# A change to a kernel

A Trainium2 kernel in raw Bass. Each change is traced through the code before it is run; then its result is given, and at the end why.

## The inputs

The reference program's inputs, by name, type and shape:

~~~text
x: float32 [128, 32, 256]
ctx_1024: float32 [128, 257, 256]
L0_xattn_Wq: float32 [256, 256]
L0_xattn_bq: float32 [256]
L0_xattn_Wk: float32 [256, 256]
L0_xattn_bk: float32 [256]
L0_xattn_Wv: float32 [256, 256]
L0_xattn_bv: float32 [256]
L0_xattn_Wo: float32 [256, 256]
L0_xattn_bo: float32 [256]
L0_attn_w_Q: float32 [256, 256]
L0_attn_w_K: float32 [256, 256]
L0_attn_w_V: float32 [256, 256]
L0_ffn_router_w: float32 [8, 256]
L0_ffn_w_gate: float32 [8, 512, 256]
L0_ffn_w_up: float32 [8, 512, 256]
L0_ffn_w_down: float32 [8, 256, 512]
L1_xattn_Wq: float32 [256, 256]
L1_xattn_Wo: float32 [256, 256]
L1_attn_W_qkv: float32 [256, 3072]
L1_attn_W_out: float32 [1024, 256]
L1_ffn_weight: float32 [256, 256]
~~~

## The kernel

This version passes the check below. Parts that the changes do not touch are left out, as marked.

~~~python
from contextlib import ExitStack
import numpy as np
import concourse.bass as bass
from concourse import mybir
F32 = mybir.dt.float32
F32R = mybir.dt.float32r
BF16 = mybir.dt.bfloat16
U32 = mybir.dt.uint32
I32 = mybir.dt.int32
ALU = mybir.AluOpType
ACT = mybir.ActivationFunctionType
AX_X = mybir.AxisListType.X
P = 128
B, T, D = 128, 32, 256
S = 257
S_EVEN = S + 1
KD = D // P
H = 16
BPG = P // T
G = B * T // P
GPS = 4
SB = -(-S // 32)
SP = SB * 32
SG = G // GPS
BPS = BPG * GPS
HPH = H // KD
XD = D // H
HG = 4
E, HID = 8, 512
# ... lines 30 to 32 left out
N_SPLIT = E * 2 * KD
N_TILES = 2 * B * T // P + E - 1
E_FIRST, E_SECOND = 3, 5
CHUNK, ROUTE_STEPS = 16, 13
READY = B - 25
D1 = 64
F1 = H * D1
QK, W_TILES = 2 * F1 // P, 3
LN_EPS = 1e-5
NEG_INF = -1e9
TABLES = {"ident": P, "pair_scale": 2, "causal": T, "cos": T, "sin": T, "ones": P, "below": P,
          "minus_half": GPS, "count": P, "from_end": 1}
# ... lines 45 to 50 stand in the diff
        self.sem, self.name, self.by = stack.enter_context(nc.semaphore(name)), name, by
        self.events = list(events)
        self.value = {e: by * (n + 1) for n, e in enumerate(self.events)}
        self.raised = 0
    def at(self, *event):
        assert self.events[self.raised] == event, (self.name, self.events[self.raised], event)
        self.raised += 1
        return self.sem, self.by
class Engine:
    def __init__(self, do):
        self.do, self.seen = do, {}
    def wait_ge(self, count, *event):
        value = count.value[event]
        if self.seen.get(count.name, 0) < value:
            self.do.wait_ge(count.sem, value)
            self.seen[count.name] = value
class Ring:
    def __init__(self, tiles):
        self.tiles, self.n, self.emptied, self.holds = tiles, 0, [None] * len(tiles), {}
    def take(self, what, count, *event):
        slot = self.n % len(self.tiles)
        self.n += 1
        before, self.emptied[slot] = self.emptied[slot], (count, *event)
        self.holds[what] = self.tiles[slot]
        return self.tiles[slot], before
    def __getitem__(self, what):
        return self.holds[what]
# ... lines 78 to 84 left out
class Signals:
    def __init__(self, nc, stack):
        def count(name, events, by=1):
            return Count(nc, stack, name, events, by)
# ... lines 89 to 95 left out
        self.w_in = {}
        for tag, names in (("x0", "kvqo"), ("s0", "qkv"), ("moe", ("router",)), ("x1", "qo"),
                           ("s1", ("qkv0", "qkv1", "qkv2", "out"))):
# ... lines 99 to 105 stand in the diff
        self.norms = {"x0": norms, "s0": norms, "x1": norms, "s1": norms, "moe": NormSignals(count, "ln_moe", ("moe",))}
        self.xT_hi, self.xT_lo = (count("xT_" + n, grid(("x0", "x1", "s1"), s, k)) for n in ("hi", "lo"))
# ... lines 108 to 111 left out
        self.k_ps, self.k = count("k_ps", between((b, k), (s, k))), count("k", between((b, k), (s, k)))
        self.v_ps = count("v_ps", grid(b, k) + grid(("s0",), s, k))
        self.v = count("v", between((b, k), (s, k)))
        self.score, self.neg_max, self.exp = count("score", cross(b)), count("neg_max", cross(b, range(2))), count("exp", cross(b, h))
# ... lines 116 to 151 left out
        self.r_qkv_ps = count("r_qkv_ps", [event for n in range(1 - GPS, G) for event in [
            *[("qk", m) for m in range((n + GPS - 1) * GPS, (n + GPS) * GPS) if m in blocks], *[("v", n, c) for c in half if n >= 0]]])
# ... lines 154 to 166 left out
def grid(*ranges):
    out = [()]
    for r in ranges:
        out = [(*head, x) for head in out for x in r]
    return out
# ... lines 172 to 175 left out
def split_product(pe, out, lhs, rhs, pieces):
    steps = []
    for k in range(pieces):
        (lh, ll), (rh, rl) = lhs(k), rhs(k)
        steps += [(lh, rh), (lh, rl), (ll, rh)]
    for n, (a, b) in enumerate(steps):
        last = pe.do.matmul(out, a, b, start=n == 0, stop=n == len(steps) - 1)
    return last
class Split:
    def __init__(self, nc, stack, name, shape, tiles=None):
        self.hi, self.lo = tiles or [stack.enter_context(nc.sbuf_tensor(f"{name}_{part}", shape, F32R)) for part in ("hi", "lo")]
    def pair(self, at):
        return at(self.hi), at(self.lo)
class Weight(Split):
    def __init__(self, nc, stack, s, tag, name, dram, stages, tiles=None):
# ... lines 191 to 196 stand in the diff
        for i, stage in enumerate(self.stages):
            sp.do.dma_start(stage[:, 0:self.columns], self.dram[:, i * self.columns:(i + 1) * self.columns]).then_inc(
                *self.s.w_in[self.tag, self.name].at(i))
    def split_hi(self, act, *some):
        for i, stage in enumerate(self.stages):
            if some and i not in some:
                continue
# ... lines 204 to 222 stand in the diff
    def __init__(self, nc, stack, s, tag, X, consts, dest, buffers=1, on_act=False, tiles=None, held=1):
        self.s, self.tag, self.X, self.consts, self.dest, self.held = s, tag, X, consts, dest, held
        self.c, self.on_act = s.norms[tag], on_act
        t = tiles or (lambda n, shape: stack.enter_context(nc.sbuf_tensor(f"ln_{n}_{tag}", shape, F32)))
# ... lines 227 to 237 left out
    def take_stats(self, dve, i, j):
        c, tag, own = self.c, self.tag, self.own(i)
        dve.do.bn_stats(self.stats[:, j, :], self.X[:, GPS * i + j, :]).then_inc(*c.stats.at(tag, i, j))
        dve.wait_ge(c.stats, tag, i, j)
        dve.do.bn_aggr(self.mv[:, own.start + j, :], self.stats[:, j, :]).then_inc(*c.aggr.at(tag, i, j))
        if j == GPS - 1:
            dve.wait_ge(c.aggr, tag, i, j)
            if self.on_act and i >= self.held:
                dve.wait_ge(c.xn if self.held > 1 else c.shift, tag, i - self.held)
            dve.do.tensor_scalar(self.var[:, own], self.mv[:, own, 1], LN_EPS, None, ALU.add).then_inc(*c.var.at(tag, i))
            if self.on_act:
                dve.do.tensor_scalar(self.minus_mean[:, own], self.mv[:, own, 0], -1.0, None, ALU.mult).then_inc(*c.mean.at(tag, i))
    def root(self, pool, i):
        c, tag, own = self.c, self.tag, self.own(i)
        pool.wait_ge(c.var, tag, i)
        if self.on_act and i >= self.held:
            pool.wait_ge(c.xn, tag, i - self.held)
        pool.do.tensor_tensor(self.rstd[:, own], self.var[:, own], self.consts["minus_half"][:, :], ALU.pow).then_inc(*c.rstd.at(tag, i))
        if self.on_act:
            pool.wait_ge(c.rstd, tag, i)
            pool.wait_ge(c.mean, tag, i)
            pool.do.tensor_tensor(self.shift[:, own], self.minus_mean[:, own], self.rstd[:, own], ALU.mult).then_inc(*c.shift.at(tag, i))
    def scale(self, dve, i):
        c, tag, first = self.c, self.tag, self.own(i).start
        dve.wait_ge(c.rstd, tag, i)
        if i >= len(self.xn):
            dve.wait_ge(c.T, tag, i - len(self.xn), KD - 1)
        for j in range(GPS):
            n = first + j
            ins = dve.do.tensor_scalar(self.rows(i)[:, j, :], self.X[:, GPS * i + j, :], self.mv[:, n, 0:1],
                                       self.rstd[:, n:n + 1], ALU.subtract, ALU.mult)
        ins.then_inc(*c.xn.at(tag, i))
    def scale_on_act(self, act, i, some=range(GPS)):
        c, tag, first = self.c, self.tag, self.own(i).start
        act.wait_ge(c.shift, tag, i)
        if i >= len(self.xn):
            act.wait_ge(c.T, tag, i - len(self.xn), KD - 1)
        for j in some:
            n = first + j
            ins = act.do.activation(self.rows(i)[:, j, :], self.X[:, GPS * i + j, :], ACT.Identity, bias=self.shift[:, n:n + 1],
                                    scale=self.rstd[:, n:n + 1])
        if some[-1] == GPS - 1:
            ins.then_inc(*c.xn.at(tag, i))
# ... lines 281 to 288 left out
        bank, emptied = ring.take(("xT", i, k), self.s.xT_lo, self.tag, i, k)
        self.turn_to(pe, i, k, bank, emptied)
    def at(self, t, i, k):
        return t[:, k, :] if t.shape[2] == GPS * P else t[:, k, i * GPS * P:(i + 1) * GPS * P]
# ... lines 293 to 300 left out
        dve.do.tensor_tensor(self.at(dest.lo, i, k), ring["xT", i, k][:, :], self.at(dest.hi, i, k).bitcast(F32),
                             ALU.subtract).then_inc(*self.s.xT_lo.at(self.tag, i, k))
    def await_turned(self, pe, i):
        pe.wait_ge(self.s.xT_hi, self.tag, i, KD - 1)
        pe.wait_ge(self.s.xT_lo, self.tag, i, KD - 1)
class Gates:
# ... lines 307 to 311 left out
    def allocate(self, nc, stack):
        self.whole = stack.enter_context(nc.sbuf_tensor("gate_whole", [P, HID], F32))
        self.hi = stack.enter_context(nc.sbuf_tensor("gate_hi", [P, HID], F32R))
# ... lines 315 to 317 left out
    def load(self, sp, p):
        e, k = divmod(p, 2 * KD)
        if p:
            sp.wait_ge(self.s.gate_left, p - 1, "lo")
        sp.do.dma_start(self.whole[:, :], self.experts[e][:, k * HID:(k + 1) * HID]).then_inc(*self.s.gate_in.at(p))
# ... lines 323 to 327 left out
    def split_lo(self, pool, p):
        pool.wait_ge(self.s.w_hi, "gate", p)
        pool.do.tensor_tensor(self.whole[:, :].bitcast(F32R), self.whole[:, :], self.hi[:, :].bitcast(F32), ALU.subtract).then_inc(
            *self.s.gate_lo.at(p))
    def leave(self, sp, p):
        e, k = divmod(p, 2 * KD)
        at = (KD * e + k % KD) * HID
# ... lines 335 to 346 left out
class Ready:
    END = 229344
    def __init__(self, nc, s, X, consts, mats):
# ... lines 350 to 355 left out
        def part(at, size, k):
            return tile[:, at:at + size].rearrange("p (k c) -> p k c", k=k)
# ... lines 358 to 361 left out
        self.ln = LayerNorm(nc, None, s, "s0", X, consts, None, 0, on_act=True, tiles=small, held=SG - 1)
        self.ln.xn.append(part(0, GPS * D, GPS))
        self.w = {"q": part(GPS * D, w, KD), "k": part(GPS * D + w, w, KD), "v": part(ctx, w, KD)}
        self.xT = part(ctx + w, KD * GPS * P, KD)
    def load(self, sp, names):
        for n in names:
            sp.do.dma_start(self.w[n], self.mats[n]).then_inc(*self.s.w_in["s0", n].at(0))
    def turn(self, pe, k, banks):
        bank, emptied = banks.take(("ready", k), self.s.t_xT, 0, k)
        self.ln.turn_to(pe, 0, k, bank, emptied)
    def keep_turned(self, act, k, banks):
        act.wait_ge(self.ln.c.T, "s0", 0, k)
        act.do.activation(self.xT[:, k, :], banks["ready", k][:, :], ACT.Copy).then_inc(*self.s.t_xT.at(0, k))
class Opening:
    EARLY = 3
    def __init__(self, nc):
# ... lines 378 to 381 left out
        self.w_in = nc.alloc_sbuf_tensor_at("w_in_first", [P, KD * D], F32, offset=self.offset + (2 * ctx + y + 6 * wide) * 4)
# ... lines 383 to 387 left out
        pieces = [split[:, i * wide:(i + 1) * wide].rearrange("p (k s) -> p k s", k=KD) for i in range(6)]
        self.ctxT = [Split(nc, None, None, None, pieces[2 * i:2 * i + 2]) for i in range(3)]
        self.stages = [loaded[:, i:i + F1] for i in (2 * ctx, 2 * ctx + F1, 0, F1, 2 * F1, 3 * F1)]
    def allocate(self, nc, stack, s, X, consts, mats):
# ... lines 392 to 401 stand in the diff
        sp.do.dma_start(self.w_in[:, :], w.rearrange("p a b -> p (a b)")).then_inc(*s.w_in["x1", "q"].at(0))
        for b in range(self.EARLY):
            sp.do.dma_start(self.ctx_in[0][:, b, :, :], ctx[0][:, b, :, :]).then_inc(*s.ctx_in[b % BPG].at("x1", b))
        for n in range(3):
            sp.wait_ge(s.y_left[n], max(t for t in range(N_TILES) if t % 3 == n))
        for n in range(2):
            sp.do.dma_start(self.y_in[:, n, :, :], y_out.rearrange("(n i g p) d -> n i p g d", n=2, i=SG, p=P)[n, 0]).then_inc(
                *s.y_in.at(0, n))
class CrossAttention:
    def __init__(self, nc, stack, s, tag, X, ctx, consts, mats, biases, first, share=None, y_out=None, x_left=None, gates=None, opening=None, ready=None):
# ... lines 412 to 415 left out
        def sb(name, shape, dt=F32):
            return stack.enter_context(nc.sbuf_tensor(f"{name}_{tag}", shape, dt))
        def split(name, shape):
            return Split(nc, stack, f"{name}_{tag}", shape)
        self.opening, self.ready = opening, ready
        self.xT = opening.xT if opening else split("xT", [P, KD, GPS * P])
        self.ln = LayerNorm(nc, stack, s, tag, X, consts, self.xT, on_act=bool(opening))
# ... lines 423 to 438 left out
        self.w = {n: Weight(nc, stack, s, tag, n, mats[n], [opening.w_in if opening else sb(f"w_in_{n}", [P, KD * D])])
# ... lines 440 to 443 left out
        self.bq = sb("bq", [P, KD, 2]) if biases else None
# ... lines 445 to 451 stand in the diff
    def sync(self, sp):
# ... lines 453 to 484 left out
        def load_y(i, some=("x", 0, 1)):
# ... lines 486 to 516 left out
        for i in range(B + 1):
# ... lines 518 to 531 left out
            if self.gates:
                piece = self.gates.step(i, 0)
                if piece is not None:
                    self.gates.load(sp, piece)
                piece = self.gates.step(i, 2)
                if piece is not None:
                    self.gates.leave(sp, piece)
            if self.ready and i in (B - 6, B - 2):
                sp.wait_ge(s.ctx_hi, tag, i + 1)
                sp.wait_ge(s.ctx_lo, tag, i + 1)
                self.ready.load(sp, "qk" if i == B - 6 else "v")
# ... lines 543 to 550 stand in the diff
            bank, emptied = banks.take(("q", n, m), s.q, tag, n, m, 1)
            self.ln.await_turned(pe, n)
            if emptied:
                pe.wait_ge(*emptied)
            w["q"].await_split(pe)
            split_product(pe, bank[:, :], lambda k: w["q"].part(k, m * P, (m + 1) * P),
                          lambda k: self.xT.pair(lambda t: t[:, k, :]), KD).then_inc(*s.q_ps.at(tag, n, m))
        def project_k(b, m):
# ... lines 559 to 562 left out
            w["k"].await_split(pe)
            if emptied:
                pe.wait_ge(*emptied)
            split_product(pe, bank[:, 0:S_EVEN], lambda k: w["k"].part(k, m * P, (m + 1) * P),
                          lambda k: self.ctxT[b % 3].pair(lambda t: t[:, k, 0:S_EVEN]), KD).then_inc(*s.k_ps.at(tag, b, m))
        def project_v(b, j):
# ... lines 569 to 572 left out
            w["v"].await_split(pe)
            if emptied:
                pe.wait_ge(*emptied)
            split_product(pe, bank[:, 0:S_EVEN], lambda k: w["v"].part(k, j * P, (j + 1) * P),
                          lambda k: self.ctxT[b % 3].pair(lambda t: t[:, k, 0:S_EVEN]), KD).then_inc(*s.v_ps.at(b, j))
# ... lines 578 to 605 left out
        def project_out(a):
            out = [banks.take(("o", 2 * a + c), s.x_out, tag, 2 * a + c) for c in range(2)]
            pe.wait_ge(s.attn, tag, 4 * a + 3)
            pe.wait_ge(s.w_in[tag, "o"], 0)
# ... lines 610 to 629 left out
        for i in range(B + self.lag + 4):
# ... lines 631 to 633 left out
            if 0 <= i - self.lag < B:
                weigh_v(i - self.lag)
# ... lines 636 to 641 stand in the diff
                        project_v(i + 2, half)
                for m in range(KD):
                    project_k(i + 2, m)
# ... lines 645 to 650 stand in the diff
                self.ln.turn(pe, n, j - 8, banks)
            if self.opening and n == SG and j in (8, 9):
# ... lines 653 to 657 left out
    def scalar(self, act):
        s, tag, banks = self.s, self.tag, self.banks
        def q(n, m):
# ... lines 661 to 665 left out
            for x in range(2):
                act.do.activation(self.q[n % 2][:, m, :, x, :], banks["q", n, m][:, :].rearrange("p (s q) -> p s q", q=T),
                                  ACT.Identity, bias=self.bq[:, m, x:x + 1] if self.biases else 0.0,
                                  scale=self.consts["pair_scale"][:, x:x + 1]).then_inc(*s.q.at(tag, n, m, x))
        def ctx_hi(b):
            g, j = b // BPG, b % BPG
            act.wait_ge(s.ctx_in[b % BPG], tag, b)
            if b >= 3:
                act.wait_ge(s.k_ps, tag, b - 3, KD - 1)
            act.do.activation(self.ctxT[b % 3].hi[:, :, 0:S], self.ctx_in[g % 2][:, j, :, :], ACT.Copy).then_inc(
# ... lines 676 to 714 left out
        for piece in range(KD):
# ... lines 716 to 719 left out
        for i in range(B + self.lag + 4):
# ... lines 721 to 728 left out
            if self.gates:
                piece = self.gates.step(i, 1)
                if piece is not None:
                    self.gates.split_hi(act, piece)
            if i + 2 < B:
# ... lines 734 to 739 stand in the diff
            if self.opening and n == SG and j in (8, 9):
                act.wait_ge(s.q_ps, tag, SG - 1, KD - 1)
                self.opening.ln.keep_hi(act, 0, j - 8, banks)
# ... lines 743 to 748 stand in the diff
            if n < SG and j in (12, 13):
                q(n, j - 12)
    def vector(self, dve):
        s, tag, banks = self.s, self.tag, self.banks
        def find_max(b, half):
            dve.wait_ge(s.score, tag, b)
            if b >= 2:
                dve.wait_ge(s.exp, tag, b - 2, HG - 1)
            r = slice(2 * half, 2 * half + 2)
            dve.do.tensor_reduce(self.neg_max[b % 2][:, r], self.ps[:, r, 0:S], AX_X, ALU.max, negate=True).then_inc(
# ... lines 759 to 774 left out
        def turn_prob(b):
            dve.wait_ge(s.exp, tag, b, HG - 1)
# ... lines 777 to 846 left out
        for piece in range(KD):
            self.ln.keep_lo(dve, 0, piece, banks)
        for i in range(B + self.lag + 4):
# ... lines 850 to 873 left out
            if self.opening and (i == 4 or j == 12 and n + 1 < SG):
                ahead = 1 if i == 4 else n + 1
                dve.wait_ge(s.y_added, ahead)
                for group in range(GPS):
                    self.ln.take_stats(dve, ahead, group)
# ... lines 879 to 881 left out
            if self.opening and n == SG:
# ... lines 883 to 896 stand in the diff
                self.ready.ln.scale(dve, 0)
            if self.ready and 0 <= i - READY < (SG - 1) * GPS:
                group, of = divmod(i - READY, GPS)
                dve.wait_ge(s.x_bias, tag, i - READY)
                self.ready.ln.take_stats(dve, group, of)
# ... lines 902 to 907 left out
    def gpsimd(self, pool):
        s, tag = self.s, self.tag
        def ctx_lo(b):
            g, j = b // BPG, b % BPG
            pool.wait_ge(s.ctx_in[b % BPG], tag, b)
            if b >= 3:
                pool.wait_ge(s.k_ps, tag, b - 3, KD - 1)
            pool.wait_ge(s.ctx_hi, tag, b)
            pool.do.tensor_tensor(self.ctxT[b % 3].lo[:, :, 0:S], self.ctx_in[g % 2][:, j, :, :],
                                  self.ctxT[b % 3].hi[:, :, 0:S].bitcast(F32), ALU.subtract).then_inc(*s.ctx_lo.at(tag, b))
# ... lines 918 to 942 left out
        for i in range(B + self.lag + 4):
# ... lines 944 to 946 left out
            if self.gates:
                piece = self.gates.step(i, 1)
                if piece is not None:
                    self.gates.split_lo(pool, piece)
            if not self.opening and n < SG and j == 5:
# ... lines 952 to 959 stand in the diff
                add_y(1, j)
# ... lines 961 to 972 left out
class SelfSoftmax:
    def __init__(self, s, order, tiles, score, scale, bound):
        self.s, self.order, self.t, self.score, self.scale, self.bound = s, order, tiles, score, scale, bound
# ... lines 976 to 979 left out
    def scores(self, pe, g, q_k):
# ... lines 981 to 987 left out
        ins.then_inc(*s.s_score.at("s1", g))
# ... lines 989 to 1047 left out
        at, self.free = self.free, self.free + -(-int(np.prod(shape[1:])) * 4 // 32) * 32
# ... lines 1049 to 1055 left out
        self.ln, self.w = ready.ln, ready.w
        self.ln.xn.append(sb("ln_xn1", [P, GPS, D]))
        self.xT = [ready.xT, sb("xT1", [P, KD, GPS * P])]
# ... lines 1059 to 1066 left out
        self.ps = stack.enter_context(nc.psum_tensor("ps_score_s0", [P, HG, 512], F32))
# ... lines 1068 to 1082 left out
        bank, emptied = banks.take(("xT", i, k), self.s.t_xT, i, k)
# ... lines 1084 to 1089 left out
    def project(self, pe, i, name, m, banks):
        bank, emptied = banks.take((name, i, m), self.s.t_kept[name], "s0", i, m)
        pe.wait_ge(self.s.t_xT, i, KD - 1)
        pe.wait_ge(self.s.w_in["s0", name], 0)
        if emptied:
            pe.wait_ge(*emptied)
        for k in range(KD):
            ins = pe.do.matmul(bank[:, :], self.w[name][:, k, m * P:(m + 1) * P], self.xT[i % 2][:, k, :], start=k == 0, stop=k == KD - 1)
        ins.then_inc(*self.s.t_ps[name].at("s0", i, m))
# ... lines 1099 to 1189 left out
        self.ln = LayerNorm(nc, stack, s, "moe", X, consts, None, 2, on_act=True)
        self.xT = [sb(f"xT{i}", [P, KD, GPS * P]) for i in range(2)]
# ... lines 1192 to 1194 left out
    def load(self, sp):
        sp.wait_ge(self.s.v_zero, "s0")
        sp.do.dma_start(self.router[:, :, 0:E], self.mats["router"]).then_inc(*self.s.w_in["moe", "router"].at(0))
# ... lines 1198 to 1204 left out
    def scale(self, act, i):
        if i >= 2:
            act.wait_ge(self.s.xn_left[i % 2], i - 2, "xn")
        self.ln.scale_on_act(act, i)
    def turn(self, pe, i, k, banks):
        bank, emptied = banks.take(("rows", i, k), self.s.m_xT, i, k)
# ... lines 1211 to 1218 left out
        bank, emptied = banks.take(("logit", i), s.route, i, 0)
# ... lines 1220 to 1289 left out
    def count(self, pe, i, banks):
        bank, emptied = banks.take(("count", i), self.s.plan, "placed", i)
        pe.wait_ge(self.s.route, i, ROUTE_STEPS - 1)
        if emptied:
            pe.wait_ge(*emptied)
        out = bank[:, 0:(GPS + 1) * E]
        for d in range(GPS + 1):
            ins = pe.do.matmul(out, (self.ones if d else self.below)[:, :],
                               self.both[:, i, GPS - d:2 * GPS + 1 - d, :].rearrange("p g e -> p (g e)"), start=d == 0, stop=d == GPS)
        ins.then_inc(*self.s.counted.at(i))
# ... lines 1300 to 1316 left out
        self.banks = Ring([stack.enter_context(nc.psum_tensor(f"ps_{i}_s0", [P, 512], F32)) for i in range(2)])
# ... lines 1318 to 1330 left out
        for g, now, j, after, rows, routed in self.steps():
# ... lines 1332 to 1348 left out
        a, router, banks = self.self, self.router, self.banks
# ... lines 1350 to 1352 left out
        for g, now, j, after, rows, routed in self.steps():
# ... lines 1354 to 1377 left out
        a, router, banks = self.self, self.router, self.banks
# ... lines 1379 to 1383 left out
        for g, now, j, after, rows, routed in self.steps():
# ... lines 1385 to 1404 left out
        a, router, banks = self.self, self.router, self.banks
# ... lines 1406 to 1412 left out
        for g, now, j, after, rows, routed in self.steps():
# ... lines 1414 to 1448 left out
        for g, now, j, after, rows, routed in self.steps():
# ... lines 1450 to 1455 left out
class Experts:
    def __init__(self, nc, stack, s, X, consts, gates, routed, places, w, xn_out, y_out, load_next):
# ... lines 1458 to 1464 left out
        self.w, self.gate_hi = w.tile, stack.enter_context(nc.sbuf_tensor("w_hi_moe", [P, E * W_GATE], F32R))
# ... lines 1466 to 1470 left out
        self.pair, self.over = sb("pair", [P, N_TILES]), sb("over", [P, N_TILES])
        self.to_pair, self.from_token = sb("to_pair", [P, N_TILES], U32), sb("from_token", [P, N_TILES], U32)
        self.x_in = [sb(f"x_in{i}", [P, D]) for i in range(4)]
        with ExitStack() as planning:
            def scratch(name, shape, dt=F32):
                return planning.enter_context(nc.sbuf_tensor(f"{name}_moe", shape, dt))
# ... lines 1477 to 1487 left out
        self.banks = Ring([ps(str(i)) for i in range(4)])
# ... lines 1489 to 1492 left out
        s, banks = self.s, self.banks
# ... lines 1494 to 1571 left out
        s, banks = self.s, self.banks
# ... lines 1573 to 1600 left out
        s, banks = self.s, self.banks
# ... lines 1602 to 1609 left out
            dve.do.tensor_scalar(self.ends[1][:, E:], total, 1.0 / P, (P / 2 - 0.5) / P, ALU.mult, ALU.add).then_inc(*s.plan.at("tiles"))
            dve.wait_ge(s.plan, "tiles")
# ... lines 1612 to 1637 left out
            tiles = self.consts["count"][0:1, 0:N_TILES].unsqueeze(2).to_broadcast([1, N_TILES, E])
# ... lines 1639 to 1665 left out
            dve.do.tensor_tensor(self.pair[:, :], self.over[:, :], code[:, 0:N_TILES], ALU.subtract).then_inc(*s.plan.at("pair"))
# ... lines 1667 to 1674 left out
        dve.do.tensor_copy(self.numbers[:, :], self.consts["count"][:, :]).then_inc(*s.plan.at("zero"))
# ... lines 1676 to 1730 left out
class BitLinear:
    def __init__(self, nc, stack, s, X, consts, weight, banks, out):
        self.s, self.X, self.consts, self.weight, self.banks, self.out = s, X, consts, weight, banks, out
# ... lines 1734 to 1737 left out
        self.wscale, self.inv_scale = sb("scale", [P, 1]), sb("inv_scale", [P, 1])
        self.wq = sb("wq", [P, KD * D], BF16)
# ... lines 1740 to 1744 left out
    def load(self, sp):
        sp.do.dma_start(self.w32[:, :], self.weight.rearrange("p a b -> p (a b)")).then_inc(*self.s.bit_w_in.at())
# ... lines 1747 to 1750 left out
        bank, emptied = self.banks.take("bit_w", self.s.bit_w, 1)
# ... lines 1752 to 1771 left out
    def take_stats(self, dve, g):
        s = self.s
        dve.wait_ge(s.s_x1, g)
        dve.do.bn_stats(self.stats[:, g, :], self.X[:, g, :]).then_inc(*s.bit_stats.at(g))
        dve.wait_ge(s.bit_stats, g)
        dve.do.bn_aggr(self.mv[:, g, :], self.stats[:, g, :]).then_inc(*s.bit_aggr.at(g))
        if g % GPS == GPS - 1:
            sg = slice(g - GPS + 1, g + 1)
            dve.wait_ge(s.bit_aggr, g)
            dve.do.tensor_scalar(self.minus_mean[:, sg], self.mv[:, sg, 0], -1.0, None, ALU.mult)
            dve.do.tensor_scalar(self.var[:, sg], self.mv[:, sg, 1], LN_EPS, None, ALU.add).then_inc(*s.bit_var.at(g // GPS))
    def root(self, pool, i):
        sg = slice(i * GPS, (i + 1) * GPS)
        pool.wait_ge(self.s.bit_var, i)
        pool.do.tensor_tensor(self.rstd[:, sg], self.var[:, sg], self.consts["minus_half"][:, :], ALU.pow).then_inc(
            *self.s.bit_rstd.at(i, "rstd"))
        pool.wait_ge(self.s.bit_rstd, i, "rstd")
        pool.do.tensor_tensor(self.shift[:, sg], self.minus_mean[:, sg], self.rstd[:, sg], ALU.mult).then_inc(
            *self.s.bit_rstd.at(i, "shift"))
    def scale_on_act(self, act, i):
        s, xn = self.s, self.xn[i % 2]
        act.wait_ge(s.bit_rstd, i, "shift")
        if i >= 2:
            act.wait_ge(s.bit_T, (i - 1) * GPS - 1)
        for j in range(GPS):
            g = i * GPS + j
            ins = act.do.activation(xn[:, j, :], self.X[:, g, :], ACT.Identity, bias=self.shift[:, g:g + 1],
                                    scale=self.rstd[:, g:g + 1])
        ins.then_inc(*s.bit_xn.at(i))
# ... lines 1801 to 1822 left out
        bank, emptied = self.banks.take(("z", g), self.s.bit_zT, g)
# ... lines 1824 to 1836 left out
        bank, emptied = self.banks.take(("bit_y", g), self.s.bit_x, g)
# ... lines 1838 to 1848 left out
        dve.do.scalar_tensor_tensor(out=self.X[:, g, :], in0=self.banks["bit_y", g][:, 0:D], scalar=self.back[:, g:g + 1],
                                    in1=self.X[:, g, :], op0=ALU.mult, op1=ALU.add).then_inc(*self.s.bit_x.at(g))
class SelfAttention1:
    def __init__(self, nc, stack, s, X, consts, mats, out, opening):
        self.s, self.X, self.consts = s, X, consts
        tag = self.tag = "s1"
        def sb(name, shape, dt=F32):
            return stack.enter_context(nc.sbuf_tensor(f"{name}_{tag}", shape, dt))
        self.xT = [opening.xT, Split(nc, stack, f"xT1_{tag}", [P, KD, GPS * P])]
        self.ln = opening.ln
# ... lines 1859 to 1861 left out
        self.v = opening.stages[0:2]
        self.t = softmax_tiles(sb, [opening.stages[i][:, c:c + H * T] for i in (4, 5) for c in (0, H * T)])
        attnT = nc.alloc_sbuf_tensor_at("attnT_s1", [P, 2 * F1], F32R, offset=opening.offset)
        self.attnT = Split(nc, None, None, None, [attnT[:, i * F1:(i + 1) * F1] for i in range(2)])
# ... lines 1866 to 1872 stand in the diff
        self.bit = BitLinear(nc, stack, s, X, consts, mats["bit"], self.banks, out)
        flat = lambda a: a[:, :, :].rearrange("p a b -> p (a b)")
        self.wqkv = [opening.wq, *opening.wkv]
        for i in (1, 2):
            self.wqkv[i].hi, self.wqkv[i].lo = [stack.enter_context(nc.sbuf_tensor(f"w_qkv{i}_s1_{part}", [P, KD * F1], F32R))
                                                for part in ("hi", "lo")]
        self.wout = Weight(nc, stack, s, tag, "out", mats["out"], [flat(a) for a in self.bit.xn])
# ... lines 1880 to 1883 left out
    def cell(self, m):
        n, part, a = m // QK, m % QK // GPS, m % GPS
        return self.cells[:, a * GPS:(a + 1) * GPS, part, :] if n % 2 else self.cells[:, a * GPS + part, :, :]
    def cell_of(self, g, m):
        n, of, part, a = g // GPS, g % GPS, m // GPS, m % GPS
# ... lines 1889 to 1891 left out
    def steps(self):
        for g in range(1 - GPS, G + 2 + 2 * GPS):
            n, part = divmod(g + GPS - 1, GPS)
            done, jd = divmod(g - GPS - 2, GPS)
# ... lines 1896 to 1901 stand in the diff
            for m in self.blocks(g):
# ... lines 1903 to 1908 left out
            if 0 <= last < G and last % GPS == GPS - 1:
                self.bit.store(sp, last // GPS)
        sp.wait_ge(s.stored, SG - 1)
    def tensor(self, pe):
        s, tag, banks = self.s, self.tag, self.banks
# ... lines 1914 to 1919 stand in the diff
            self.wqkv[i].await_split(pe)
            split_product(pe, bank[:, :], lambda k: self.wqkv[i].part(k, c * P, (c + 1) * P),
                          lambda k: self.xT[n % 2].pair(lambda a: a[:, k, :]), KD).then_inc(*s.r_qkv_ps.at("qk", m))
        def project_v(g, c):
            n, j = g // GPS, g % GPS
            bank, emptied = banks.take(("v", g, c), s.s_v, tag, g, c)
            self.ln.await_turned(pe, n)
            if emptied:
                pe.wait_ge(*emptied)
            self.wqkv[2].await_split(pe)
            split_product(pe, bank[:, :], lambda k: self.xT[n % 2].pair(lambda a: a[:, k, j * P:(j + 1) * P]),
                          lambda k: self.wqkv[2].part(k, c * 512, (c + 1) * 512), KD).then_inc(*s.r_qkv_ps.at("v", g, c))
# ... lines 1932 to 1934 left out
        def project_out(g):
# ... lines 1936 to 1940 left out
            self.wout.await_split(pe)
            split_product(pe, bank[:, 0:D], lambda k: self.attnT.pair(lambda a: a[:, k * P:(k + 1) * P]),
                          lambda k: self.wout.part(k, 0, D), F1 // P).then_inc(*s.a_o_ps.at(g))
        for g, now, before, out, n, part, done, jd, last in self.steps():
# ... lines 1945 to 1970 left out
    def scalar(self, act):
        s, tag, banks = self.s, self.tag, self.banks
        def prepare(i):
            for k in range(KD):
                if i >= 2:
                    act.wait_ge(s.r_qkv_ps, "v", (i - 1) * GPS - 1, self.NB - 1)
                self.ln.keep_hi(act, i, k, banks, self.xT[i % 2])
        def keep_v(g, c):
            act.wait_ge(s.r_qkv_ps, "v", g, c)
# ... lines 1980 to 1983 left out
        def attn_hi(g, c):
# ... lines 1985 to 1987 left out
            act.do.activation(self.attn_part(self.attnT.hi, c), self.out_part(c), ACT.Copy).then_inc(*s.a_hi.at(g, c))
        for w in self.wqkv[1:]:
            w.split_hi(act)
        for g, now, before, out, n, part, done, jd, last in self.steps():
# ... lines 1992 to 2003 left out
            if n < SG and part == 3:
# ... lines 2005 to 2011 stand in the diff
        def prepare(i):
            for k in range(KD):
                if i >= 2:
                    dve.wait_ge(s.r_qkv_ps, "v", (i - 1) * GPS - 1, self.NB - 1)
                self.ln.keep_lo(dve, i, k, banks, self.xT[i % 2])
        def rotate(m):
            by_batch = lambda a: a.rearrange("p (n q) -> p n q", q=T)
            n, part, bank = m // QK, m % QK // GPS, banks["qk", m]
            dve.wait_ge(s.r_qkv_ps, "qk", m)
            if n:
                dve.wait_ge(s.s_score, tag, (n - 1) * GPS + part)
# ... lines 2023 to 2029 left out
        def attn_lo(g, c):
            dve.wait_ge(s.s_pv, tag, g)
            if g:
                dve.wait_ge(s.a_o_ps, g - 1)
# ... lines 2034 to 2043 stand in the diff
            if before:
# ... lines 2045 to 2058 stand in the diff
                self.bit.quantise(dve, done)
            if 0 <= done < SG and jd == 2:
                self.bit.round_z(dve, done)
            if n < SG and part == 3:
# ... lines 2063 to 2069 left out
            if 0 <= last < G:
                self.bit.add(dve, last)
    def gpsimd(self, pool):
        s = self.s
        def rotate(m):
            e, cell = m % W_TILES, self.cell(m)
# ... lines 2076 to 2085 stand in the diff
def build(nc, a, out):
    with ExitStack() as stack:
        def sb(name, shape):
            return stack.enter_context(nc.sbuf_tensor(name, shape, F32))
# ... lines 2090 to 2097 left out
        pe, dve, act, pool, sp = Engine(nc.tensor), Engine(nc.vector), Engine(nc.scalar), Engine(nc.gpsimd), Engine(nc.sync)
# ... lines 2099 to 2106 left out
        def run(stage):
            with nc.Block() as block:
                @block.tensor
                def _(eng):
# ... lines 2111 to 2113 left out
                def _(eng):
# ... lines 2115 to 2117 left out
                def _(eng):
# ... lines 2119 to 2121 left out
                def _(eng):
# ... lines 2123 to 2125 left out
                def _(eng):
# ... lines 2127 to 2134 left out
        opening = Opening(nc)
# ... lines 2136 to 2167 left out
        "count": np.tile(rows, (P, 1)),
# ... lines 2169 to 2179 left out
    piece, row = np.arange(KD)[:, None], np.arange(P)[None, :]
# ... lines 2181 to 2216 left out
~~~

## The check

Each version is built for the chip and then run in the instruction-level simulator with its race detector on. The run must end, and the outputs must be finite and agree with the reference within bounds. A version can fail by a data race, a semaphore race, a deadlock, NaN or inf, wrong values, a read of memory that it has not written, or a refusal by the build. The simulator fills memory that was never written with NaN and refuses most reads of bytes that still belong to an earlier tile.

## Change 1, to the kernel above

~~~diff
--- before.py
+++ after.py
@@ -45,6 +45,7 @@
 ROUND = 1.5 * 2.0 ** 23
 STAGES = ("x0", "s0", "moe", "x1", "s1")
 CROSS = ("x0", "x1")
+POOL_SPLIT = (("s1", "qkv0"), ("s1", "qkv2"), ("s1", "out"))
 SELF = ("s0", "s1")
 class Count:
     def __init__(self, nc, stack, name, events, by=1):
@@ -99,7 +100,8 @@
             for n in names:
                 self.w_in[tag, n] = count(f"w_in_{tag}_{n}", [(i,) for i in range(pieces_of(tag, n))], 16)
         pieces = [(tag, n, i) for tag, n in self.w_in if n not in ("o", "router") and tag != "s0" for i in range(pieces_of(tag, n))]
-        self.w_lo, self.gate_lo = count("w_lo", pieces), count("gate_lo", grid(range(N_SPLIT)))
+        self.w_lo = count("w_lo", [piece for piece in pieces if piece[:2] not in POOL_SPLIT])
+        self.gate_lo = count("gate_lo", grid(range(N_SPLIT)) + [piece for piece in pieces if piece[:2] in POOL_SPLIT])
         later = [n for n, piece in enumerate(pieces) if piece[0] != "x0"][0]
         self.w_hi = count("w_hi", pieces[:later] + grid(("gate",), range(N_SPLIT)) + pieces[later:])
         norms = NormSignals(count, "ln", ("x0", "s0", "x1", "s1"))
@@ -191,6 +193,7 @@
         shape = list(dram.shape)
         super().__init__(nc, stack, f"w_{name}_{tag}", [P, int(np.prod(shape[1:]))], tiles)
         self.s, self.tag, self.name, self.stages, self.width = s, tag, name, stages, shape[2]
+        self.lo_done = s.gate_lo if (tag, name) in POOL_SPLIT else s.w_lo
         self.dram = dram.rearrange("p a b -> p (a b)")
         self.columns = int(np.prod(shape[1:])) // len(stages)
     def load(self, sp):
@@ -204,19 +207,19 @@
             c = slice(i * self.columns, (i + 1) * self.columns)
             act.wait_ge(self.s.w_in[self.tag, self.name], len(self.stages) - 1)
             act.do.activation(self.hi[:, c], stage[:, 0:self.columns], ACT.Copy).then_inc(*self.s.w_hi.at(self.tag, self.name, i))
-    def split_lo(self, dve, *some):
+    def split_lo(self, engine, *some):
         for i, stage in enumerate(self.stages):
             if some and i not in some:
                 continue
             c = slice(i * self.columns, (i + 1) * self.columns)
-            dve.wait_ge(self.s.w_in[self.tag, self.name], len(self.stages) - 1)
-            dve.wait_ge(self.s.w_hi, self.tag, self.name, i)
-            dve.do.tensor_tensor(self.lo[:, c], stage[:, 0:self.columns], self.hi[:, c].bitcast(F32), ALU.subtract).then_inc(
-                *self.s.w_lo.at(self.tag, self.name, i))
+            engine.wait_ge(self.s.w_in[self.tag, self.name], len(self.stages) - 1)
+            engine.wait_ge(self.s.w_hi, self.tag, self.name, i)
+            engine.do.tensor_tensor(self.lo[:, c], stage[:, 0:self.columns], self.hi[:, c].bitcast(F32), ALU.subtract).then_inc(
+                *self.lo_done.at(self.tag, self.name, i))
     def await_split(self, pe):
         last = len(self.stages) - 1
         pe.wait_ge(self.s.w_hi, self.tag, self.name, last)
-        pe.wait_ge(self.s.w_lo, self.tag, self.name, last)
+        pe.wait_ge(self.lo_done, self.tag, self.name, last)
     def part(self, k, c0, c1):
         return self.pair(lambda t: t[:, k * self.width + c0:k * self.width + c1])
 class LayerNorm:
@@ -392,10 +395,16 @@
         assert nc.sbuf_base == self.offset
         stack.enter_context(nc.sbuf_tensor("opening", [P, self.size], F32))
         split = self.split
+        self.ps = stack.enter_context(nc.psum_tensor("ps_score_x1", [P, HG, 512], F32))
         self.xT = Split(nc, stack, "xT_first", [P, KD, GPS * P])
         self.ln = LayerNorm(nc, stack, s, "s1", X, consts, self.xT, on_act=True)
         self.wq = Weight(nc, stack, s, "s1", "qkv0", mats[0], self.stages[0:2], [split[:, i * KD * F1:(i + 1) * KD * F1] for i in range(2)])
         self.wkv = [Weight(nc, stack, s, "s1", f"qkv{i}", mats[i], self.stages[2 * i:2 * i + 2], (None, None)) for i in (1, 2)]
+    def project(self, pe, s, c, bank):
+        self.ln.await_turned(pe, 0)
+        self.wq.await_split(pe)
+        split_product(pe, bank, lambda k: self.wq.part(k, c * P, (c + 1) * P),
+                      lambda k: self.xT.pair(lambda a: a[:, k, :]), KD).then_inc(*s.r_qkv_ps.at("qk", c))
     def load(self, sp, s, X, x_left, w, ctx, y_out):
         sp.wait_ge(s.up_ps, N_TILES - 1)
         sp.do.dma_start(X[:, 0:GPS, :], x_left[:, 0:GPS, :]).then_inc(*s.y_in.at(0, "x"))
@@ -445,7 +454,7 @@
         self.v_out = [nc.dram_tensor(f"v_out{i}_{tag}", (P, HG * SB * (XD + 1)), F32, kind="Internal").ap()
                       for i in range(4)] if self.v_is_k else None
         self.y_in = opening.y_in if opening else None
-        self.ps = stack.enter_context(nc.psum_tensor(f"ps_score_{tag}", [P, HG, 512], F32))
+        self.ps = opening.ps if opening else stack.enter_context(nc.psum_tensor(f"ps_score_{tag}", [P, HG, 512], F32))
         self.banks = Ring([stack.enter_context(nc.psum_tensor(f"ps_{i}_{tag}", [P, 512], F32)) for i in range(3)])
         self.ps_v = stack.enter_context(nc.psum_tensor(f"ps_v_{tag}", [P, 2, HG, XD + 1], F32))
         assert not ready or nc.sbuf_base <= ready.limit
@@ -543,8 +552,7 @@
         if self.opening:
             sp.wait_ge(s.ctx_hi, tag, B - 1)
             sp.wait_ge(s.ctx_lo, tag, B - 1)
-            for w in self.opening.wkv:
-                w.load(sp)
+            self.opening.wkv[0].load(sp)
     def tensor(self, pe):
         s, tag, w, banks = self.s, self.tag, self.w, self.banks
         def project_q(n, m):
@@ -636,6 +644,9 @@
             a, rest = divmod(i - self.lag - 9, BPS // 2)
             if not rest and a >= 0 and self.opening:
                 project_out(a)
+            if self.opening and 0 <= i - B - 1 < 2:
+                pe.wait_ge(s.exp, tag, B - 1, HG - 1)
+                self.opening.project(pe, s, i - B - 1, self.ps[:, i - B - 1, :])
             if i + 2 < B:
                 if not self.v_is_k:
                     for half in range(2):
@@ -645,6 +656,8 @@
             p, odd = divmod(i - self.lag - 2, 2)
             if not odd and 0 <= p < B // 2:
                 turn_weighed(p)
+            if self.opening and 0 <= i - B - 3 < 2:
+                self.opening.project(pe, s, i - B - 1, self.ps[:, i - B - 1, :])
             if not rest and a >= 0 and not self.opening:
                 project_out(a)
             if n < SG and j in (8, 9):
@@ -734,6 +747,8 @@
                 k(i + 2)
             if self.opening and n < SG and j in (6, 7):
                 self.ln.scale_on_act(act, n, range(2 * (j - 6), 2 * (j - 6) + 2))
+            if self.opening and n == SG and j in (6, 7):
+                self.opening.ln.scale_on_act(act, 0, range(2 * (j - 6), 2 * (j - 6) + 2))
             if n < SG and j in (8, 9):
                 act.wait_ge(s.q_ps, tag, n - 1, KD - 1)
                 self.ln.keep_hi(act, n, j - 8, banks)
@@ -743,6 +758,8 @@
             if self.opening and 0 <= i - (B - 2) < 2:
                 act.wait_ge(s.k_ps, tag, B - 1, KD - 1)
                 self.opening.wq.split_hi(act, i - (B - 2))
+            if self.opening and i == B + 4:
+                self.opening.ln.scale_on_act(act, 1)
             if self.ready and 0 <= i - (B - 2) < KD:
                 act.wait_ge(s.ctx_lo, tag, B - 1)
                 self.ready.keep_turned(act, i - (B - 2), banks)
@@ -883,14 +900,12 @@
                 if j == 4:
                     for group in range(GPS):
                         self.opening.ln.take_stats(dve, 0, group)
-                if j == 7:
-                    self.opening.ln.scale(dve, 0)
                 if j in (8, 9):
                     dve.wait_ge(s.q_ps, tag, SG - 1, KD - 1)
                     self.opening.ln.keep_lo(dve, 0, j - 8, banks)
-            if self.opening and 0 <= i - B < 2:
-                dve.wait_ge(s.k_ps, tag, B - 1, KD - 1)
-                self.opening.wq.split_lo(dve, i - B)
+            if self.opening and i == B + 1:
+                for group in range(GPS):
+                    self.opening.ln.take_stats(dve, 1, group)
             if self.ready and i == B - 6:
                 dve.wait_ge(s.ctx_hi, tag, B - BPG - 1)
                 dve.wait_ge(s.ctx_lo, tag, B - BPG - 1)
@@ -952,8 +967,13 @@
                 self.ln.root(pool, n)
             if self.opening and (i == 5 or j == 13 and n + 1 < SG):
                 self.ln.root(pool, 1 if i == 5 else n + 1)
-            if self.opening and n == SG and j == 6:
+            if self.opening and n == SG and j == 5:
                 self.opening.ln.root(pool, 0)
+            if self.opening and 0 <= i - B < 2:
+                pool.wait_ge(s.k_ps, tag, B - 1, KD - 1)
+                self.opening.wq.split_lo(pool, i - B)
+            if self.opening and i == B + 2:
+                self.opening.ln.root(pool, 1)
             if self.ready and 0 <= i - READY < (SG - 1) * GPS and (i - READY) % GPS == GPS - 1:
                 self.ready.ln.root(pool, (i - READY) // GPS)
             if n == 1 and j < 4 and self.opening:
@@ -1866,7 +1886,7 @@
         self.R = R = P // D1
         order = HeadOrder(R, lambda r, n: n * R + r)
         halves = stack.enter_context(nc.psum_tensor(f"ps_halves_{tag}", [P, BPG, 512], F32))
-        self.banks = Ring([stack.enter_context(nc.psum_tensor(f"ps_{i}_{tag}", [P, 512], F32)) for i in range(4)])
+        self.banks = Ring([opening.ps[:, i, :] for i in range(HG)])
         self.out = halves[:, :, 256:512].rearrange("p b (n q) -> p b n q", q=T)
         self.soft = SelfSoftmax(s, order, self.t, halves[:, 0:R, 0:order.NH * T].rearrange("p r (n q) -> p r n q", q=T),
                                 D1 ** -0.5, consts["causal"][:, :])
@@ -1896,6 +1916,7 @@
             yield g, 0 <= g < G, 1 <= g <= G, 2 <= g < G + 2, n + 1, part, done, jd, g - GPS - 5
     def sync(self, sp):
         s = self.s
+        self.wqkv[2].load(sp)
         self.wout.load(sp)
         self.bit.load(sp)
         for g, now, before, out, n, part, done, jd, last in self.steps():
@@ -1914,6 +1935,8 @@
         def project(m):
             n, i, c = m // QK, m % QK // (QK // 2), m % (QK // 2)
             bank, emptied = banks.take(("qk", m), s.r_w, m)
+            if m < len(banks.tiles):
+                return
             self.ln.await_turned(pe, n)
             if emptied:
                 pe.wait_ge(*emptied)
@@ -2005,7 +2028,7 @@
                 prepare(n)
             if 0 <= last < G:
                 self.bit.keep_turned(act, last)
-            if n < SG and part == 2:
+            if 1 < n < SG and part == 2:
                 self.ln.scale_on_act(act, n)
     def vector(self, dve):
         s, tag, banks = self.s, self.tag, self.banks
@@ -2034,10 +2057,8 @@
             dve.wait_ge(s.a_hi, g, c)
             dve.do.tensor_tensor(self.attn_part(self.attnT.lo, c), self.out_part(c), self.attn_part(self.attnT.hi, c).bitcast(F32),
                                  ALU.subtract).then_inc(*s.a_lo.at(g, c))
-        self.wqkv[1].split_lo(dve)
         for g, now, before, out, n, part, done, jd, last in self.steps():
             if g == 1:
-                self.wout.split_lo(dve)
                 self.bit.sum_rows(dve)
             if g == 2:
                 self.bit.quantise_weight(dve)
@@ -2045,14 +2066,14 @@
                 self.soft.mask(dve, g - 1)
             for m in self.blocks(g):
                 rotate(m)
-            if g == -1:
-                self.wqkv[2].split_lo(dve)
+            if g == 1 - GPS:
+                self.wqkv[1].split_lo(dve)
             if out:
                 attn_lo(g - 2, 1)
                 attn_lo(g - 2, 0)
             if before:
                 self.soft.divide(dve, g - 1)
-            if n < SG and part < 2:
+            if 1 < n < SG and part < 2:
                 for i in (2 * part, 2 * part + 1):
                     self.ln.take_stats(dve, n, i)
             if 0 <= done < SG and jd == 1:
@@ -2076,10 +2097,13 @@
             pool.wait_ge(s.r_w, m)
             pool.wait_ge(s.r_moved[e], m, 1)
             pool.do.tensor_tensor(cell, cell, self.moved[e][:, :].rearrange("p (g q) -> p g q", g=GPS), ALU.add).then_inc(*s.r_rot.at(m))
+        self.wqkv[2].split_lo(pool)
         for g, now, before, out, n, part, done, jd, last in self.steps():
+            if g == 1:
+                self.wout.split_lo(pool)
             for m in self.blocks(g):
                 rotate(m)
-            if n < SG and part == 1:
+            if 1 < n < SG and part == 1:
                 self.ln.root(pool, n)
             if 0 <= g - 3 < G and (g - 3) % GPS == GPS - 1:
                 self.bit.root(pool, (g - 3) // GPS)
~~~

### Trace

1. Hunks in order.
 - `POOL_SPLIT` names qkv0, qkv2 and out. Their events leave `w_lo` and are appended to `gate_lo`.
 - `Weight` gets `lo_done`. `split_lo` takes any engine, and `await_split` waits on `lo_done`.
 - `Opening` allocates `ps_score_x1` (4 PSUM banks) and gains `project`. Cross attention x1 borrows that PSUM.
 - Of `opening.wkv`, x1's sync loads only qkv1. s1's sync loads qkv2.
 - x1's PE projects qk blocks 0..3 of s1 at i = B+1..B+4.
 - ACT scales s1 groups 0 and 1 in x1. DVE takes group 1's stats, and Pool takes roots 0 and 1 and qkv0's split.
 - s1's ring becomes the four banks of `opening.ps`. `project(m)` returns after the take for m < 4.
 - In s1, work on n = 1 is skipped, qkv1's split moves to g = -3, and the splits of qkv2 and out go to Pool.

2. Event order, since `at` asserts it. `gate_lo` holds 32 gate events, then qkv0 0,1, qkv2 0,1 and out 0,1. Pool emits the gates, then qkv0 at i = 128, 129, qkv2 at the start of s1, and out at g = 1. The orders match, and Pool is the only incrementer. What is left in `w_lo` for s1 is qkv1, on DVE. `w_hi` is unchanged.

3. Loop positions. BPS = 16. The stats lines `i == 4` (ahead = 1) and `j == 12` (ahead = n+1) fit n = i//16 + 1, so n == SG = 8 covers i = 112..127. The s1 group 0 chain then runs as DVE stats at 116, Pool root at 117, ACT scale at 118 and 119, and turns at 120 and 121. Each waits backwards: `pool.wait_ge(c.var…)`, `act.wait_ge(c.shift…)`. The old root stood at j == 6, too late for an ACT scale at j = 6 without stalling; now it is at 5.

4. Does `scale_on_act` have its inputs for s1? The norm was already built with `on_act=True`, so `mean` and `shift` existed for it. `c.xn` for s1 group 0 moves from DVE to ACT. ACT emits x1's groups up to 7 (i = 102, 103) before s1's 0, and 1 at i = 132. The grid order x1, s1 holds.

5. Group 1 reuses the single-held tiles. DVE at i = 129 overwrites `stats` and `mv`; their only readers are earlier DVE instructions, which DVE's waits for `aggr` and, in `keep_lo`, for `c.T` of group 0 cover. At j = 3 it waits `c.shift` of group 0 before writing `var` and `minus_mean`, both of which Pool had read by then. Pool's root at 130 waits `c.xn` of group 0 before overwriting `rstd` and `shift`. ACT at 132 finds len(xn) = 1 and waits `c.T` of (0, KD-1), raised by PE at 121. The rows are safe. X rows 4..7 are last produced by `project_out(2)` and `(3)`, about a hundred iterations earlier; the line that adds them to X is left out, as it is for group 0.

6. qkv0's split on Pool. It keeps `k_ps` of B-1 before writing over the context tiles, then `w_in` and `w_hi`. ACT raises `w_hi` at 126 and 127. The operands are SBUF and fp32, the same form that the gate split uses on Pool, so no PSUM is touched. The block removed from DVE took waits on `k_ps`, `w_in` and `w_hi`; the DVE successors printed have their own waits.

7. PE's early products. At i = 129 it waits `exp` of (127, HG-1). Can DVE still be reading the scores? `neg_max` is the exp's input, with half 1 covering heads 2 and 3; the wait inside exp is left out, but the score tile was already recycled on this basis. Then `await_turned(0)` and `await_split` follow. The blocks are c = 0, 1 at 129, 130 and, from `i - B - 1` with `i - B - 3` in 0..1, c = 2, 3 at 131, 132. The loop ends at B+lag+3, so lag ≥ 1 is needed; lag's value is left out, and a V product behind its softmax suggests at least that.

8. Does this form a cycle? PE at 129 waits Pool's 129, which waits ACT's 127 and `k_ps` from PE's 125. Pool's wait on DVE's 129 comes only at 130, after both splits. DVE at 129 may need PE's 129, which is reachable. ACT at 132 waits Pool's 130. All edges point backwards or to the same trip without returning.

9. Same mathematics? s1's `project(m)` for m < 4 has n = 0, i = 0, c = m, so weights qkv0 and xT[0] = `opening.xT`. `Opening.project` uses the same parts. Events qk 0..3 open `r_qkv_ps`, and s1 continues at 4 in g = -2. At g = -3 only blocks are running, so takes 0..3 get slots 0..3, whose `emptied` is None. Bank c receives `ps[:, c, :]`, and ring slot c is `opening.ps[:, c, :]`. They coincide. Take 4 waits `r_w` of 0.

10. PSUM. x1 needs 4 + 3 banks and 2·4·17·4 = 544 bytes for `ps_v`, which takes one more: 8. s1 needs 4 + 4 = 8. `assert nc.sbuf_base == self.offset` means the earlier stage's SBUF tiles are closed when the four banks are taken; its PSUM tiles are entered on the same stack and close with them. The allocation lines in `build` are left out.

11. qkv2's stages are floats 2048..4095 of `loaded`, inside the context area (2·4·2·257 = 4112). The load now starts s1, still behind SP's waits on `ctx_hi` and `ctx_lo` of B-1. These stages also hold softmax tiles. The earlier split ran on DVE, before `soft.mask`; now Pool reads them. What holds the mask back? Pool's split precedes every `rotate`, and the mask takes scores of rotated blocks, so `r_rot` of later Pool instructions stands between. Each Pool core does its share of instructions in turn, so a later instruction's completion covers the read; that fits what the Trainium skill says of Q7 completion. The scores' wait line itself is left out.

12. qkv1's split at g = -3 follows rotates 0..3. Rotate 3 may need Pool's rotate 0, which stands behind qkv2's load and ACT's `split_hi`; neither waits for DVE. PE first needs qkv1 at m = 8, g = -1. `attnT` overlays these stages only from g = 2, after PE's wait on `w_lo`.

13. out's split on Pool at g = 1 waits `w_hi`. The old DVE call stood at the head of g = 1, so ACT's matching split could not need DVE's later work; Pool's rotates at g = 1 need that work too, so no new loop appears. The stages are `bit.xn`, first rewritten by ACT after `bit_rstd`, raised by Pool later in its own queue. That closes the reuse.

14. In s1, n = 1 is skipped alike in stats, root and scale (`1 < n`), while PE's `turn` and `prepare(1)` remain, and the turn reads group 1's rows made in x1. No work is lost or doubled.

15. Weighing: nothing found fails on the printed lines. The riskiest new access is PE writing qk 0 and 1 into the score banks, closed by `pe.wait_ge(s.exp, tag, B - 1, HG - 1)`; next is Pool's read of qkv2's stages. The remaining doubt is in the omitted allocation, lag and score-wait lines. The version is expected to pass.

Verdict before the run: it passes the check (chance of passing: 80 in 100).

### Result

The version passed the check. It also gave the right result on a Trainium2 chip.

## Why change 1 passed

A near version read memory that it had not written, or went out of bounds:

~~~text
RuntimeError: Attempt to read data for psum tensor ps_0_s1 (id: 24) accessed memory that's potentially conflicting with
  - ps_score_x1 (line 456, 
~~~

From that version to this one:

~~~diff
--- before.py
+++ after.py
@@ -396,4 +396,5 @@
         stack.enter_context(nc.sbuf_tensor("opening", [P, self.size], F32))
         split = self.split
+        self.ps = stack.enter_context(nc.psum_tensor("ps_score_x1", [P, HG, 512], F32))
         self.xT = Split(nc, stack, "xT_first", [P, KD, GPS * P])
         self.ln = LayerNorm(nc, stack, s, "s1", X, consts, self.xT, on_act=True)
@@ -454,5 +455,5 @@
                       for i in range(4)] if self.v_is_k else None
         self.y_in = opening.y_in if opening else None
-        self.ps = stack.enter_context(nc.psum_tensor(f"ps_score_{tag}", [P, HG, 512], F32))
+        self.ps = opening.ps if opening else stack.enter_context(nc.psum_tensor(f"ps_score_{tag}", [P, HG, 512], F32))
         self.banks = Ring([stack.enter_context(nc.psum_tensor(f"ps_{i}_{tag}", [P, 512], F32)) for i in range(3)])
         self.ps_v = stack.enter_context(nc.psum_tensor(f"ps_v_{tag}", [P, 2, HG, XD + 1], F32))
@@ -1885,6 +1886,6 @@
         self.R = R = P // D1
         order = HeadOrder(R, lambda r, n: n * R + r)
-        self.banks = Ring([stack.enter_context(nc.psum_tensor(f"ps_{i}_{tag}", [P, 512], F32)) for i in range(4)])
         halves = stack.enter_context(nc.psum_tensor(f"ps_halves_{tag}", [P, BPG, 512], F32))
+        self.banks = Ring([opening.ps[:, i, :] for i in range(HG)])
         self.out = halves[:, :, 256:512].rearrange("p b (n q) -> p b n q", q=T)
         self.soft = SelfSoftmax(s, order, self.t, halves[:, 0:R, 0:order.NH * T].rearrange("p r (n q) -> p r n q", q=T),
~~~

The change makes data cross a stage border in PSUM. `self.opening.project(pe, s, i - B - 1, self.ps[:, i - B - 1, :])` writes qk blocks 0 to 3 of s1 while x1 still runs. In s1, `project(m)` returns at `if m < len(banks.tiles):` after its `take`, so s1 reads those products through ring slots 0 to 3 without writing them.

That holds because both sides name one tile. `Opening.allocate` opens `ps_score_x1`, x1 borrows it by `self.ps = opening.ps if opening else ...`, and s1 builds `self.banks = Ring([opening.ps[:, i, :] for i in range(HG)])`. Block c lies in bank c of a tile that outlives x1. The wait on `s.exp` for `B - 1, HG - 1` precedes the first overwrite of the scores.

The near version let x1 open the score tile and gave s1 four new tiles `ps_{i}_s1`. The read of `ps_0_s1` was refused as conflicting with `ps_score_x1`: those bytes still belonged to the earlier tile, because s1 had written nothing there. The three hunks remove exactly that change of owner. The rule is the checker's ownership rule, shown by the message. The near version's behaviour on a chip was not run; the overlap in the message makes it likely that the products lay at the address read.

The trace in hindsight. The forecast was right. Step 9 decided it: takes 0 to 3 get slots 0 to 3, and "ring slot c is `opening.ps[:, c, :]`", so the products of x1 and the reads of s1 share a tile. Step 10 placed the allocation before x1 but did not ask whether the tile stays open into s1.



Steps 7, 10, 11 and 13 lean on left-out lines: the value of `lag`, the softmax waits, the allocation in `build`, the scores' wait and ACT's call that splits `out`. The pass settles for the simulator that these hold; the chip run gave the right result as well.

To carry over. When a stage leaves results in PSUM for the next stage and the next stage skips its own write, check that both use the same tile, opened outside the earlier stage, and that each ring slot is the bank that was filled. Most reads through a new tile name at an equal address, before anything is written under that name, are refused by the checker.
